# A change to a kernel

A Trainium2 kernel in raw Bass. Each change is traced through the code before it is run; then its result is given, and at the end why.

## The inputs

From the reference program:

~~~python
kernel_name = 'mk_adaln_ffn_d2_seqx_r4_a31d63'
~~~

The reference program's inputs, by name, type and shape:

~~~text
x: float32 [32, 64, 1024]
itok_B_0_15: int32 [32]
L0_cond_weights: float32 [16, 64, 64]
L0_ffn_w12: float32 [2048, 1024]
L0_ffn_b12: float32 [2048]
L0_ffn_w3: float32 [1024, 1024]
L0_ffn_b3: float32 [1024]
L1_cond_W: float32 [1024, 1024]
L1_cond_lora_A: float32 [16, 1024, 16]
L1_cond_lora_B: float32 [16, 16, 1024]
L1_ffn_W_org: float32 [1024, 1024]
L1_ffn_lora_down: float32 [8, 1024, 64]
L1_ffn_lora_up: float32 [8, 64, 1024]
L1_ffn_lora_keys: float32 [8, 128]
L1_ffn_Wq: float32 [128, 1024]
~~~

## The kernel

This version passes the check below. Parts that the changes do not touch are left out, as marked.

~~~python
from contextlib import ExitStack
import concourse.bass as bass
from concourse import mybir
from concourse.alu_op_type import AluOpType as ALU
F32 = mybir.dt.float32
F32R = mybir.dt.float32r
I32 = mybir.dt.int32
ACT = mybir.ActivationFunctionType
AX_X = mybir.AxisListType.X
P = 128
B, S, D = 32, 64, 1024
K = D // P
HALVES = 2
TOK = B * S // HALVES
TN = 512
TILES = TOK // TN
BT = TN // S
BH = TOK // S
PAIRS = BH // 2
RANK = 16
E, ER = 8, 64
KE = E * ER // P
NCOND = 16
SHARE = 6
UPGATE = 0
DOWN = UPGATE + 2 * K
LORA_A = DOWN + K
LINEAR = LORA_A + TILES
EXPERT_IN = LINEAR + K
FINAL = EXPERT_IN + KE
UNITS = FINAL + K + K // 2
USES = UNITS // 2
LOADS = USES - 1
BANK_USES = [22, 22, 21, 21, 2, 2]
FULLS = [22, 4, 21, 0, 1]
USE_UPGATE, USE_DOWN, USE_LINEAR, USE_EXPERT = 0, 8, 12, 16
USE_FINAL = [18, 18, 17, 17]
EXPERT_BANK = [0, 2, 4, 0]
EXPERT_USE = [16, 16, 1, 17]
EXPERT_FILL = [17, 17, 1, 18]
FINAL_FILL = [19, 1, 18]
KEY = 128
SCORE_SCALE = 1.0 / (S * KEY ** 0.5)
USE_XR = 0
def build(nc, x_pairs, x_t, idx, cond_w, w_upgate, b_upgate, w_down, b_down,
          w_linear, lora_a, lora_b, w_org, exp_in, exp_out, keys_t, wq_t, out_t):
    with ExitStack() as ctx:
        def sb(name, shape, dt=F32):
            return ctx.enter_context(nc.sbuf_tensor(name, shape, dt))
        def sem(name):
            return ctx.enter_context(nc.semaphore(name))
        even_hi, even_lo = sb("even_hi", [P, K, TOK], F32R), sb("even_lo", [P, K, TOK], F32R)
# ... lines 53 to 59 left out
        x_raw = sb("x_raw", [P, 2, K * P])
        gathered = sb("gathered", [P, TILES, D])
        x_slots = [x_raw[:, 0, :], x_raw[:, 1, :], gathered[:, 0, :], gathered[:, 1, :]]
        mix = sb("mix", [P, PAIRS, P])
        work = sb("work", [P, 4, TN])
        idx_sb = sb("idx_sb", [1, B + BH], I32)
        b_up_sb = sb("b_up_sb", [P, 2 * K])
# ... lines 67 to 75 left out
        coef_rows = sb("coef_rows", [BH, E, ER])
        coef = sb("coef", [P, KE, BH])
        banks = ctx.enter_context(nc.psum_tensor("banks", [P, 8, TN], F32))
        mixed = [banks[:, 4 + 2 * j:6 + 2 * j, :].rearrange("p a (c m) -> p (a c) m", m=P) for j in range(2)]
        router = banks[:, 7, :]
        small_loaded = sem("small_loaded")
        idx_loaded = sem("idx_loaded")
        mix_zeroed = sem("mix_zeroed")
        consts_made = sem("consts_made")
        raw_loaded = [sem(f"raw_loaded{s}") for s in range(2)]
        x_loaded = [sem(f"x_loaded{c}") for c in range(4)]
        a_gathered = [sem(f"a_gathered{s}") for s in range(2)]
        w_hi_done = [sem(f"w_hi_done{s}") for s in range(2)]
        w_ready = [sem(f"w_ready{s}") for s in range(2)]
        unit_done = [sem(f"unit_done{s}") for s in range(2)]
        cond_gathered = sem("cond_gathered")
        cond_begun = sem("cond_begun")
        b_gathered = sem("b_gathered")
        b_hi_done = sem("b_hi_done")
        b_split = sem("b_split")
        wq_loaded = sem("wq_loaded")
        mixed_full = [sem(f"mixed_full{j}") for j in range(2)]
        h_hi_done = sem("h_hi_done")
        h_ready = [sem(f"h_ready{j}") for j in range(2)]
        bank_full = [sem(f"bank_full{b}") for b in range(5)]
        bank_free = [sem(f"bank_free{b}") for b in range(6)]
        gated_hi_done = [sem(f"gated_hi_done{t}") for t in range(TILES)]
# ... lines 103 to 110 left out
        g_ready = [sem(f"g_ready{t}") for t in range(TILES)]
        q_full = sem("q_full")
# ... lines 113 to 118 left out
        rows_done = sem("rows_done")
        coef_full = sem("coef_full")
        coef_ready = sem("coef_ready")
        out_ready = [sem(f"out_ready{b}") for b in range(4)]
        out_stored = [sem(f"out_stored{b}") for b in range(4)]
        stored = [sem(f"stored{b}") for b in range(4)]
        passed = sem("passed")
        FIRST = 1
        def start_from_one(eng, semaphores):
            for semaphore in semaphores:
                eng.sem_inc(semaphore, FIRST)
        def wait_alone(eng, semaphore, count):
            eng.wait_ge(semaphore, count)
            eng.sem_inc(passed, 1)
        def use(h, u):
            return h * USES + u
        def load_count(h, pair, gather_seen):
            return h * LOADS + pair + 1 - gather_seen
        def tok(t):
            return slice(t * TN, (t + 1) * TN)
        def wait_group(eng, h, b, s, fills, pair):
            if b % 2 == 0:
                eng.wait_ge(bank_full[b], h * FULLS[b] + fills)
            else:
                eng.wait_ge(unit_done[s], FIRST + use(h, pair) + 1)
        def in_order(unit):
            return unit.rearrange("p k m -> p (k m)")
        def as_gathered(raw):
            return raw.rearrange("p (b k r) -> p b k r", k=K, r=RANK)
        def of_gather(unit):
            return unit.rearrange("p k (b r) -> p b k r", r=RANK)
        def chunk(buf, k, t):
            return buf[:, bass.ds(k, 1), tok(t)].rearrange("p a n -> p (a n)")
        def gather_mixing(eng, half, js, semaphore, pairs=(0, PAIRS)):
            with eng.Fori(*pairs) as pair:
                for j in js:
                    v = eng.value_load(idx_sb[0:1, bass.ds(half * BH + pair * 2 + j, 1)],
                                       min_val=0, max_val=NCOND - 1)
                    r = slice(j * S, (j + 1) * S)
                    eng.dma_start(mix[r, bass.ds(pair, 1), r].rearrange("p a m -> p (a m)"),
                                  cond_w[v]).then_inc(semaphore, 16)
        def sync_engine(sp):
            sp.dma_start(idx_sb[:, 0:B], idx).then_inc(idx_loaded, 16)
            sp.dma_start(idx_sb[:, B:B + BH], idx[:, 0:BH]).then_inc(idx_loaded, 16)
            sp.wait_ge(idx_loaded, 32)
            sp.wait_ge(mix_zeroed, 1)
            gather_mixing(sp, 0, (0, 1), cond_begun, (SHARE, PAIRS))
            def load(h, pair, s, src, seen):
                sp.wait_ge(w_ready[s], FIRST + use(h, pair))
                sp.dma_start(w_raw[:, s, :], src).then_inc(raw_loaded[s], 16)
            def half(h):
                for s in range(2):
                    load(h, UPGATE // 2, s, w_upgate[s], 0)
                wait_alone(sp, q_full, FIRST + h)
                wait_alone(sp, b_split, FIRST + h * K)
                with sp.Fori(0, PAIRS // 4) as q:
                    for c in range(4):
                        sp.wait_ge(mixed_full[c % 2], FIRST + h * (PAIRS // 2) + q * (1 + c // 2))
                        sp.dma_start(x_slots[c], x_pairs[h * PAIRS + q * 4 + c]).then_inc(x_loaded[c], 16)
                with sp.Fori(1, K) as m:
                    for s in range(2):
                        load(h, UPGATE // 2 + m, s, w_upgate[m * 2 + s], 0)
                with sp.Fori(0, K // 2) as i:
                    for s in range(2):
                        load(h, DOWN // 2 + i, s, w_down[i * 2 + s], 0)
                sp.wait_ge(idx_loaded, 32)
                for t in range(TILES):
                    wait_alone(sp, w_ready[t], FIRST + use(h, LORA_A // 2))
                    with sp.Fori(0, BT) as b:
                        v = sp.value_load(idx_sb[0:1, bass.ds(h * BH + t * BT + b, 1)],
                                          min_val=0, max_val=NCOND - 1)
                        sp.dma_start(w_raw[:, t, bass.ds(b * P, P)], lora_a[v]).then_inc(a_gathered[t], 16)
                with sp.Fori(0, K // 2) as i:
                    for s in range(2):
                        load(h, LINEAR // 2 + i, s, w_linear[i * 2 + s], 1)
                for s in range(2):
                    load(h, EXPERT_IN // 2, s, exp_in[s], 1)
                sp.wait_ge(b_split, FIRST + (h + 1) * K)
                sp.dma_start(gathered[:, 0, :], wq_t).then_inc(wq_loaded, 16)
                for s in range(2):
                    load(h, EXPERT_IN // 2 + 1, s, exp_in[2 + s], 1)
                with sp.Fori(0, 2) as q:
                    srcs = [w_org[q * 4], w_org[q * 4 + 1], exp_out[q * 2],
                            w_org[q * 4 + 2], w_org[q * 4 + 3], exp_out[q * 2 + 1]]
                    for j, src in enumerate(srcs):
                        load(h, FINAL // 2 + q * 3 + j // 2, j % 2, src, 1)
            with sp.Fori(0, HALVES) as h:
                half(h)
            load(HALVES, 0, 0, w_upgate[0], 0)
        def pool_engine(pool):
            start_from_one(pool, stored)
            pool.wait_ge(idx_loaded, 32)
            pool.wait_ge(mix_zeroed, 1)
            gather_mixing(pool, 0, (1,), cond_gathered, (0, SHARE))
            for dst, src in ((b_up_sb, b_upgate), (b_dn_sb, b_down), (keys_sb, keys_t)):
                pool.dma_start(dst[:, :], src).then_inc(small_loaded, 16)
            pool.memset(mask[:, :], 1.0).then_inc(consts_made, 1)
            pool.memset(ident[:, :], 0.0).then_inc(consts_made, 1)
            pool.wait_ge(consts_made, 2)
            pool.affine_select(out=mask[:, :], in_=mask[:, :], compare_op=ALU.is_ge, fill=0.0, base=0,
                               pattern=[[-RANK, BT]], channel_multiplier=1).then_inc(consts_made, 1)
            pool.wait_ge(consts_made, 3)
            pool.affine_select(out=mask[:, :], in_=mask[:, :], compare_op=ALU.is_ge, fill=0.0, base=RANK - 1,
                               pattern=[[RANK, BT]], channel_multiplier=-1).then_inc(consts_made, 1)
            pool.affine_select(out=ident[:, :], in_=ident[:, :], compare_op=ALU.not_equal, fill=1.0, base=0,
                               pattern=[[-1, BH]], channel_multiplier=1).then_inc(consts_made, 1)
            def load_xres(h, n, t):
                pool.dma_start(work[:, t, :], x_t[n, :, bass.ds(h * TOK + t * TN, TN)]).then_inc(
                    xres_loaded[t], 16)
            def half(h):
                for j in range(2):
                    wait_alone(pool, mixed_full[j], FIRST + (h + 1) * (PAIRS // 2))
                for b in range(BH):
                    v = pool.value_load(idx_sb[0:1, bass.ds(h * BH + b, 1)], min_val=0, max_val=NCOND - 1)
                    r = (b % BT) * RANK
                    pool.dma_start(gathered[r:r + RANK, b // BT, :], lora_b[v]).then_inc(b_gathered, 16)
                gather_mixing(pool, h + 1, (0, 1), cond_gathered)
                for t in range(TILES):
                    pool.wait_ge(bank_free[2 + t], FIRST + h * BANK_USES[2] + USE_DOWN)
                    load_xres(h, 0, t)
                with pool.Fori(0, K // 2 - 1) as i:
                    for j in range(2):
                        for t in range(TILES):
                            b = 2 * j + t
                            pool.wait_ge(bank_free[b], FIRST + h * BANK_USES[b] + USE_DOWN + i + 1)
                            load_xres(h, i * 2 + j + 1, t)
                for t in range(TILES):
                    pool.wait_ge(bank_free[t], FIRST + h * BANK_USES[t] + USE_DOWN + K // 2)
                    load_xres(h, K - 1, t)
                with pool.Fori(0, K // 2) as i:
                    for b in range(4):
                        pool.wait_ge(out_ready[b], h * (K // 2) + i + 1)
                        pool.dma_start(out_t[i * 2 + b // 2, :, bass.ds(h * TOK + (b % 2) * TN, TN)],
                                       work[:, b, :]).then_inc(out_stored[b], 16)
                    for b in range(4):
                        pool.wait_ge(out_stored[b], (h * (K // 2) + i + 1) * 16)
                        pool.sem_inc(stored[b], 1)
            with pool.Fori(0, HALVES) as h:
                half(h)
        def tensor_engine(pe):
            start_from_one(pe, unit_done + mixed_full + [q_full])
            def product(out, stat_hi, stat_lo, mov_hi, mov_lo, start, stop):
                pe.matmul(out, stat_hi, mov_hi, start=start, stop=False)
                pe.matmul(out, stat_hi, mov_lo, start=False, stop=False)
                return pe.matmul(out, stat_lo, mov_hi, start=False, stop=stop)
            def chunks(b, s, hi, lo, t, count=K, tile0=0, start=True, stop=True, last_wait=None):
                for k in range(count):
                    if k == count - 1 and last_wait is not None:
                        last_wait()
                    last = product(banks[:, b, :], w_hi[:, s, tile0 + k, :], w_lo[:, s, tile0 + k, :],
                                   hi[:, k, tok(t)], lo[:, k, tok(t)],
                                   start and k == 0, stop and k == count - 1)
                return last
            def half(h):
                wait_alone(pe, cond_gathered, (h * BH + SHARE) * 16)
                with pe.Fori(0, PAIRS // 4) as q:
                    for c in range(4):
                        j, i = c % 2, q * 2 + c // 2
                        pe.wait_ge(x_loaded[c], (h * (PAIRS // 4) + q + 1) * 16)
                        pe.wait_ge(h_ready[j], FIRST + h * (PAIRS // 2) + i)
                        matrix = mix[:, bass.ds(q * 4 + c, 1), :].rearrange("p a m -> p (a m)")
                        for k in range(K):
                            last = pe.matmul(mixed[j][:, k, :], x_slots[c][:, k * P:(k + 1) * P], matrix,
                                             start=True, stop=True)
                        last.then_inc(mixed_full[j], 1)
                with pe.Fori(0, K) as m:
                    for s in range(2):
                        pe.wait_ge(w_ready[s], FIRST + use(h, UPGATE // 2 + m) + 1)
                        for t in range(TILES):
                            b = 2 * s + t
                            for j in range(2):
                                pe.wait_ge(h_ready[j], FIRST + h * (PAIRS // 2) + (t + 1) * (PAIRS // 4))
                            pe.wait_ge(bank_free[b], FIRST + h * BANK_USES[b] + USE_UPGATE + m)
                            chunks(b, s, even_hi, even_lo, t).then_inc(unit_done[s] if t else bank_full[b], 1)
                with pe.Fori(0, K // 2) as i:
                    for s in range(2):
                        pe.wait_ge(w_ready[s], FIRST + use(h, DOWN // 2 + i) + 1)
                        for t in range(TILES):
                            b = 2 * s + t
                            pe.wait_ge(bank_free[b], FIRST + h * BANK_USES[b] + USE_DOWN + i)
                            pe.wait_ge(gated_ready[t], h * K + K - 1)
                            chunks(b, s, odd_hi, odd_lo, t,
                                   last_wait=lambda: pe.wait_ge(gated_ready[t], h * K + K),
                                   ).then_inc(unit_done[s] if t else bank_full[b], 1)
                for t in range(TILES):
                    pe.wait_ge(w_ready[t], FIRST + use(h, LORA_A // 2) + 1)
                    pe.wait_ge(x1_ready[t], h * K + K - 1)
                    chunks(4 + t, t, even_hi, even_lo, t,
                           last_wait=lambda: pe.wait_ge(x1_ready[t], h * K + K),
                           ).then_inc(unit_done[t], 1)
                with pe.Fori(0, K // 2) as i:
                    for s in range(2):
                        pe.wait_ge(w_ready[s], FIRST + use(h, LINEAR // 2 + i) + 1)
                        for t in range(TILES):
                            b = 2 * s + t
                            pe.wait_ge(bank_free[b], FIRST + h * BANK_USES[b] + USE_LINEAR + i)
                            chunks(b, s, even_hi, even_lo, t, stop=False)
                            pe.wait_ge(xr_ready[t], h + 1)
                            product(banks[:, b, :], bs[:, 0, s, t], bs[:, 1, s, t], xr[:, 0, tok(t)],
                                    xr[:, 1, tok(t)], False, True).then_inc(unit_done[s] if t else bank_full[b], 1)
                for e in range(KE):
# ... lines 320 to 340 left out
                    if e == 1:
                        pe.wait_ge(rows_done, h + 1)
                        pe.wait_ge(consts_made, 5)
                        for k in range(KE):
                            rows = coef_rows[:, 2 * k:2 * k + 2, :].rearrange("b e r -> b (e r)")
                            last = pe.matmul(router[:, 64 + k * BH:64 + (k + 1) * BH], rows, ident[:, :],
                                             start=True, stop=True)
                        last.then_inc(coef_full, 1)
                with pe.Fori(0, 2) as q:
                    for j in range(6):
                        s = j % 2
                        pe.wait_ge(w_ready[s], FIRST + use(h, FINAL // 2 + q * 3 + j // 2) + 1)
                        if j % 3 < 2:
                            for t in range(TILES):
                                b = 2 * (j % 3) + t
                                pe.wait_ge(bank_free[b], FIRST + h * BANK_USES[b] + USE_FINAL[b] + q * 2 + j // 3)
                                last = chunks(b, s, odd_hi, odd_lo, t, stop=False)
                            if t == TILES - 1:
                                last.then_inc(unit_done[s], 1)
                        else:
                            for b in range(4):
                                pe.wait_ge(g_ready[b % 2], (h + 1) * KE)
                                last = chunks(b, s, g_hi, g_lo, b % 2, count=KE, tile0=KE * (b // 2),
                                              start=False)
                                last.then_inc(unit_done[s] if b == 3 else bank_full[b], 1)
            pe.wait_ge(cond_begun, (2 * PAIRS - SHARE) * 16)
            with pe.Fori(0, HALVES) as h:
                half(h)
        def scalar_engine(act):
            def split(h, pair, s, seen=0, gather=False):
                raw = w_raw[:, s, :]
                if gather:
                    act.wait_ge(a_gathered[s], (h + 1) * BT * 16)
                else:
                    act.wait_ge(raw_loaded[s], load_count(h, pair, seen) * 16)
                act.wait_ge(unit_done[s], FIRST + use(h, pair))
                hi = w_hi[:, s, :, :]
                act.copy(of_gather(hi) if gather else in_order(hi), as_gathered(raw) if gather else raw
                         ).then_inc(w_hi_done[s], 1)
            def half(h):
                act.wait_ge(bank_free[3], FIRST + h * BANK_USES[3])
                with act.Fori(0, PAIRS // 2) as i:
                    for j in range(2):
                        act.wait_ge(mixed_full[j], FIRST + h * (PAIRS // 2) + i + 1)
                        act.copy(even_hi[:, :, bass.ds((i * 2 + j) * P, P)], mixed[j]).then_inc(h_hi_done, 1)
                for t in range(TILES):
                    act.wait_ge(stored[t], FIRST + h * (K // 2))
                act.wait_ge(small_loaded, 48)
                with act.Fori(0, K) as m:
                    split(h, UPGATE // 2 + m, 1)
                    for t in range(TILES):
                        wait_group(act, h, t, 0, USE_UPGATE + m + 1, UPGATE // 2 + m)
                        act.sem_inc(passed, 1)
                        act.activation(work[:, t, :], banks[:, t, :], ACT.Silu,
                                       bias=b_up_sb[:, bass.ds(m, 1)]).then_inc(bank_free[t], 1)
                    split(h, UPGATE // 2 + m + 1, 0)
                    for t in range(TILES):
                        act.wait_ge(bank_free[2 + t], FIRST + h * BANK_USES[2] + USE_UPGATE + m + 1)
                        act.copy(chunk(odd_hi, m, t),
                                 work[:, 2 + t, :]).then_inc(gated_hi_done[t], 1)
                def down(i, last):
                    for s in range(2):
                        if s == 0:
                            split(h, DOWN // 2 + i, 1)
                        else:
                            split(h, DOWN // 2 + i + 1, 0, gather=last)
                        for t in range(TILES):
                            b = 2 * s + t
                            act.wait_ge(bank_free[b], FIRST + h * BANK_USES[b] + USE_DOWN + i + 1)
                            act.copy(chunk(even_hi, i * 2 + s, t),
                                     work[:, 2 + t, :]).then_inc(x1_hi_done[t], 1)
# ... lines 412 to 414 left out
                def split_linear(pair, s, n):
                    act.wait_ge(unit_done[s], FIRST + use(h, pair))
                    act.copy(bs[:, 0, s], gathered[:, :, bass.ds(n * P, P)]).then_inc(b_hi_done, 1)
                    split(h, pair, s, seen=1)
# ... lines 419 to 425 left out
                def linear(i, last):
                    for s in range(2):
# ... lines 428 to 433 left out
                        for t in range(TILES):
                            b = 2 * s + t
                            wait_group(act, h, b, s, USE_LINEAR + i + 1, LINEAR // 2 + i)
                            act.copy(chunk(odd_hi, i * 2 + s, t),
                                     banks[:, b, :]).then_inc(y_hi_done[t], 1)
                with act.Fori(0, K // 2 - 1) as i:
                    linear(i, False)
# ... lines 441 to 446 left out
                def expert_hi(e):
                    for t in range(TILES):
                        b = EXPERT_BANK[e] + t
                        act.wait_ge(bank_free[b], FIRST + h * BANK_USES[b] + EXPERT_USE[e] + 1)
                        act.copy(g_hi[:, e, tok(t)], work[:, 2 + t, :]).then_inc(g_hi_done[t], 1)
                expert_hi(0)
                split(h, EXPERT_IN // 2 + 1, 1, seen=1)
# ... lines 454 to 457 left out
                with act.Fori(0, 2) as q:
                    for j in range(1, 7):
                        split(h, FINAL // 2 + q * 3 + j // 2, j % 2, seen=1)
            act.wait_ge(idx_loaded, 32)
            act.wait_ge(mix_zeroed, 1)
            gather_mixing(act, 0, (0,), cond_begun, (0, SHARE))
            split(0, 0, 0)
            with act.Fori(0, HALVES) as h:
                half(h)
        def vector_engine(dve):
            start_from_one(dve, w_ready + [b_split] + h_ready + bank_free)
            def lo(out, value, hi):
                return dve.tensor_tensor(out, value, hi.bitcast(F32), ALU.subtract)
            def split(h, pair, s, gather=False):
                dve.wait_ge(w_hi_done[s], use(h, pair) + 1)
                raw = w_raw[:, s, :]
                view, raw = (of_gather, as_gathered(raw)) if gather else (in_order, raw)
                lo(view(w_lo[:, s, :, :]), raw, view(w_hi[:, s, :, :])).then_inc(w_ready[s], 1)
            dve.memset(mix[:, :, :], 0.0).then_inc(mix_zeroed, 1)
            def half(h):
                with dve.Fori(0, PAIRS // 2) as i:
                    for j in range(2):
                        dve.wait_ge(h_hi_done, h * PAIRS + i * 2 + j + 1)
                        cols = bass.ds((i * 2 + j) * P, P)
                        lo(even_lo[:, :, cols], mixed[j], even_hi[:, :, cols]).then_inc(h_ready[j], 1)
                for t in range(TILES):
                    wait_alone(dve, stored[2 + t], FIRST + h * (K // 2))
                dve.wait_ge(small_loaded, 48)
                with dve.Fori(0, K) as m:
                    split(h, UPGATE // 2 + m, 1)
                    split(h, UPGATE // 2 + m + 1, 0)
                    for t in range(TILES):
                        dve.wait_ge(bank_free[t], FIRST + h * BANK_USES[t] + USE_UPGATE + m + 1)
                        wait_group(dve, h, 2 + t, 1, USE_UPGATE + m + 1, UPGATE // 2 + m)
                        dve.scalar_tensor_tensor(out=work[:, 2 + t, :], in0=banks[:, 2 + t, :],
                                                 scalar=b_up_sb[:, bass.ds(m + K, 1)], in1=work[:, t, :],
                                                 op0=ALU.add, op1=ALU.mult).then_inc(bank_free[2 + t], 1)
                        dve.wait_ge(gated_hi_done[t], h * K + m + 1)
                        lo(chunk(odd_lo, m, t), work[:, 2 + t, :], chunk(odd_hi, m, t)).then_inc(
                            gated_ready[t], 1)
                def down(i, last):
                    for s in range(2):
                        split(h, DOWN // 2 + i + s, 1 - s, gather=last and s == 1)
# ... lines 501 to 513 left out
                def split_linear(pair, s, n):
                    dve.wait_ge(b_hi_done, h * K + n + 1)
                    lo(bs[:, 1, s], gathered[:, :, bass.ds(n * P, P)], bs[:, 0, s]).then_inc(b_split, 1)
                    split(h, pair, s)
# ... lines 518 to 562 left out
                dve.tensor_copy(coef[:, :, :].rearrange("p k b -> p (k b)"),
                                router[:, 64:64 + KE * BH]).then_inc(coef_ready, 1)
                dve.wait_ge(coef_ready, h + 1)
                def expert(e):
                    for t in range(TILES):
                        b = EXPERT_BANK[e] + t
                        wait_group(dve, h, b, e % 2, EXPERT_FILL[e], EXPERT_IN // 2 + e // 2)
                        dve.tensor_tensor(work[:, 2 + t, :].rearrange("p (b n) -> p b n", n=S),
                                          banks[:, b, :].rearrange("p (b n) -> p b n", n=S),
                                          coef[:, e, t * BT:(t + 1) * BT].unsqueeze(2).to_broadcast([P, BT, S]),
                                          ALU.mult).then_inc(bank_free[b], 1)
                        dve.wait_ge(g_hi_done[t], h * KE + e + 1)
                        lo(g_lo[:, e, tok(t)], work[:, 2 + t, :], g_hi[:, e, tok(t)]).then_inc(g_ready[t], 1)
                expert(0)
                split(h, EXPERT_IN // 2 + 1, 1)
                expert(1)
                split(h, FINAL // 2, 0)
                expert(2)
                expert(3)
                with dve.Fori(0, 2) as q:
                    for j in range(6):
                        split(h, FINAL // 2 + q * 3 + (j + 1) // 2, (j + 1) % 2)
                        if j % 3 < 2:
                            continue
                        for b in range(4):
                            i, t = q * 2 + j // 3, b % 2
                            n = i * 2 + b // 2
                            if b < 3:
                                dve.wait_ge(bank_full[b], h * FULLS[b] + FINAL_FILL[b] + i)
                            else:
                                dve.wait_ge(unit_done[j % 2], FIRST + use(h, FINAL // 2 + q * 3 + j // 2) + 1)
                            dve.wait_ge(stored[b], FIRST + h * (K // 2) + i)
                            dve.tensor_tensor(work[:, b, :], banks[:, b, :], chunk(even_hi, n, t).bitcast(F32),
                                              ALU.add).then_inc(bank_free[b], 1)
                            dve.wait_ge(bank_free[b], FIRST + h * BANK_USES[b] + USE_FINAL[b] + i + 1)
                            dve.tensor_tensor(work[:, b, :], work[:, b, :], chunk(even_lo, n, t).bitcast(F32),
                                              ALU.add).then_inc(out_ready[b], 1)
            split(0, 0, 0)
            with dve.Fori(0, HALVES) as h:
                half(h)
        with nc.Block() as block:
            @block.sync
            def _(sp):
                sync_engine(sp)
            @block.gpsimd
            def _(pool):
                pool_engine(pool)
            @block.tensor
            def _(pe):
                tensor_engine(pe)
            @block.scalar
            def _(act):
                scalar_engine(act)
            @block.vector
            def _(dve):
                vector_engine(dve)
def kernel(x, itok_B_0_15, L0_cond_weights, L0_ffn_w12, L0_ffn_b12, L0_ffn_w3, L0_ffn_b3,
# ... lines 620 to 624 left out
    def units(w):
        w = np.asarray(w)
        n = w.shape[1] // P
        return w.reshape(-1, P, n, P).transpose(2, 1, 0, 3).reshape(n, P, -1)
# ... lines 629 to 635 left out
    ins = {
        "x_pairs": x.reshape(B // 2, P, D),
        "x_t": x.reshape(B * S, K, P).transpose(1, 2, 0),
        "idx": np.asarray(itok_B_0_15).reshape(1, B),
        "cond_w": np.asarray(L0_cond_weights),
        "w_upgate": upgate,
        "b_upgate": b12.reshape(2 * K, P).T,
        "w_down": units(np.asarray(L0_ffn_w3).T),
# ... lines 644 to 651 left out
        "wq_t": np.asarray(L1_ffn_Wq).T.reshape(K, P, KEY).transpose(1, 0, 2).reshape(P, K * KEY),
    }
    ins = {name: np.ascontiguousarray(a) for name, a in ins.items()}
    nc = bacc.Bacc("TRN2", target_bir_lowering=False, num_devices=1, dynamic_dma_scratch_size=8192)
    args = {name: nc.dram_tensor(name + "_in", a.shape, mybir.dt.from_np(a.dtype), kind="ExternalInput").ap()
            for name, a in ins.items()}
    out_t = nc.dram_tensor("out_t", (K, P, B * S), F32, kind="ExternalOutput").ap()
    build(nc, out_t=out_t, **args)
# ... lines 660 to 663 left out
~~~

## The check

Each version is built for the chip and then run in the instruction-level simulator with its race detector on. The run must end, and the outputs must be finite and agree with the reference within bounds. A version can fail by a data race, a semaphore race, a deadlock, NaN or inf, wrong values, a read of memory that it has not written, or a refusal by the build. The simulator fills memory that was never written with NaN and refuses most reads of bytes that still belong to an earlier tile.

## Change 1, to the kernel above

~~~diff
--- before.py
+++ after.py
@@ -21,7 +21,9 @@
 E, ER = 8, 64
 KE = E * ER // P
 NCOND = 16
-SHARE = 6
+SLOTS = 4
+ROUNDS = PAIRS // SLOTS
+MIXED_BANK = [4, 6, 0, 2]
 UPGATE = 0
 DOWN = UPGATE + 2 * K
 LORA_A = DOWN + K
@@ -42,7 +44,7 @@
 KEY = 128
 SCORE_SCALE = 1.0 / (S * KEY ** 0.5)
 USE_XR = 0
-def build(nc, x_pairs, x_t, idx, cond_w, w_upgate, b_upgate, w_down, b_down,
+def build(nc, x_pairs, x_t, idx, cond_t, w_upgate, b_upgate, w_down, b_down,
           w_linear, lora_a, lora_b, w_org, exp_in, exp_out, keys_t, wq_t, out_t):
     with ExitStack() as ctx:
         def sb(name, shape, dt=F32):
@@ -60,6 +62,7 @@
         x_raw = sb("x_raw", [P, 2, K * P])
         gathered = sb("gathered", [P, TILES, D])
         x_slots = [x_raw[:, 0, :], x_raw[:, 1, :], gathered[:, 0, :], gathered[:, 1, :]]
+        cond_sb = sb("cond_sb", [P, NCOND, S])
         mix = sb("mix", [P, PAIRS, P])
         work = sb("work", [P, 4, TN])
         idx_sb = sb("idx_sb", [1, B + BH], I32)
@@ -76,7 +79,7 @@
         coef_rows = sb("coef_rows", [BH, E, ER])
         coef = sb("coef", [P, KE, BH])
         banks = ctx.enter_context(nc.psum_tensor("banks", [P, 8, TN], F32))
-        mixed = [banks[:, 4 + 2 * j:6 + 2 * j, :].rearrange("p a (c m) -> p (a c) m", m=P) for j in range(2)]
+        mixed = [banks[:, b:b + 2, :].rearrange("p a (c m) -> p (a c) m", m=P) for b in MIXED_BANK]
         router = banks[:, 7, :]
         small_loaded = sem("small_loaded")
         idx_loaded = sem("idx_loaded")
@@ -88,15 +91,15 @@
         w_hi_done = [sem(f"w_hi_done{s}") for s in range(2)]
         w_ready = [sem(f"w_ready{s}") for s in range(2)]
         unit_done = [sem(f"unit_done{s}") for s in range(2)]
-        cond_gathered = sem("cond_gathered")
-        cond_begun = sem("cond_begun")
+        cond_loaded = sem("cond_loaded")
+        mix_made = [sem(f"mix_made{j}") for j in range(2)]
         b_gathered = sem("b_gathered")
         b_hi_done = sem("b_hi_done")
         b_split = sem("b_split")
         wq_loaded = sem("wq_loaded")
-        mixed_full = [sem(f"mixed_full{j}") for j in range(2)]
+        mixed_full = [sem(f"mixed_full{c}") for c in range(SLOTS)]
         h_hi_done = sem("h_hi_done")
-        h_ready = [sem(f"h_ready{j}") for j in range(2)]
+        h_ready = [sem(f"h_ready{c}") for c in range(SLOTS)]
         bank_full = [sem(f"bank_full{b}") for b in range(5)]
         bank_free = [sem(f"bank_free{b}") for b in range(6)]
         gated_hi_done = [sem(f"gated_hi_done{t}") for t in range(TILES)]
@@ -119,7 +122,7 @@
         rows_done = sem("rows_done")
         coef_full = sem("coef_full")
         coef_ready = sem("coef_ready")
-        out_ready = [sem(f"out_ready{b}") for b in range(4)]
+        x1_summed = sem("x1_summed")
         out_stored = [sem(f"out_stored{b}") for b in range(4)]
         stored = [sem(f"stored{b}") for b in range(4)]
         passed = sem("passed")
@@ -149,32 +152,31 @@
             return unit.rearrange("p k (b r) -> p b k r", r=RANK)
         def chunk(buf, k, t):
             return buf[:, bass.ds(k, 1), tok(t)].rearrange("p a n -> p (a n)")
-        def gather_mixing(eng, half, js, semaphore, pairs=(0, PAIRS)):
-            with eng.Fori(*pairs) as pair:
-                for j in js:
-                    v = eng.value_load(idx_sb[0:1, bass.ds(half * BH + pair * 2 + j, 1)],
-                                       min_val=0, max_val=NCOND - 1)
-                    r = slice(j * S, (j + 1) * S)
-                    eng.dma_start(mix[r, bass.ds(pair, 1), r].rearrange("p a m -> p (a m)"),
-                                  cond_w[v]).then_inc(semaphore, 16)
+        def make_mixing(eng, copy, half, j):
+            rows = slice(j * S, (j + 1) * S)
+            with eng.Fori(0, PAIRS) as pair:
+                v = eng.value_load(idx_sb[0:1, bass.ds(half * BH + pair * 2 + j, 1)],
+                                   min_val=0, max_val=NCOND - 1)
+                copy(mix[rows, bass.ds(pair, 1), rows].rearrange("p a m -> p (a m)"),
+                     cond_sb[rows, bass.ds(v, 1), :].rearrange("p a m -> p (a m)")).then_inc(mix_made[j], 1)
         def sync_engine(sp):
             sp.dma_start(idx_sb[:, 0:B], idx).then_inc(idx_loaded, 16)
             sp.dma_start(idx_sb[:, B:B + BH], idx[:, 0:BH]).then_inc(idx_loaded, 16)
-            sp.wait_ge(idx_loaded, 32)
-            sp.wait_ge(mix_zeroed, 1)
-            gather_mixing(sp, 0, (0, 1), cond_begun, (SHARE, PAIRS))
             def load(h, pair, s, src, seen):
                 sp.wait_ge(w_ready[s], FIRST + use(h, pair))
                 sp.dma_start(w_raw[:, s, :], src).then_inc(raw_loaded[s], 16)
             def half(h):
+                def load_x(q):
+                    for c in range(SLOTS):
+                        sp.wait_ge(mixed_full[c], FIRST + h * ROUNDS + q)
+                        sp.dma_start(x_slots[c], x_pairs[h * PAIRS + q * SLOTS + c]).then_inc(x_loaded[c], 16)
+                wait_alone(sp, q_full, FIRST + h)
+                wait_alone(sp, b_split, FIRST + h * K)
+                load_x(0)
                 for s in range(2):
                     load(h, UPGATE // 2, s, w_upgate[s], 0)
-                wait_alone(sp, q_full, FIRST + h)
-                wait_alone(sp, b_split, FIRST + h * K)
-                with sp.Fori(0, PAIRS // 4) as q:
-                    for c in range(4):
-                        sp.wait_ge(mixed_full[c % 2], FIRST + h * (PAIRS // 2) + q * (1 + c // 2))
-                        sp.dma_start(x_slots[c], x_pairs[h * PAIRS + q * 4 + c]).then_inc(x_loaded[c], 16)
+                for q in range(1, ROUNDS):
+                    load_x(q)
                 with sp.Fori(1, K) as m:
                     for s in range(2):
                         load(h, UPGATE // 2 + m, s, w_upgate[m * 2 + s], 0)
@@ -207,9 +209,6 @@
             load(HALVES, 0, 0, w_upgate[0], 0)
         def pool_engine(pool):
             start_from_one(pool, stored)
-            pool.wait_ge(idx_loaded, 32)
-            pool.wait_ge(mix_zeroed, 1)
-            gather_mixing(pool, 0, (1,), cond_gathered, (0, SHARE))
             for dst, src in ((b_up_sb, b_upgate), (b_dn_sb, b_down), (keys_sb, keys_t)):
                 pool.dma_start(dst[:, :], src).then_inc(small_loaded, 16)
             pool.memset(mask[:, :], 1.0).then_inc(consts_made, 1)
@@ -226,13 +225,14 @@
                 pool.dma_start(work[:, t, :], x_t[n, :, bass.ds(h * TOK + t * TN, TN)]).then_inc(
                     xres_loaded[t], 16)
             def half(h):
-                for j in range(2):
-                    wait_alone(pool, mixed_full[j], FIRST + (h + 1) * (PAIRS // 2))
+                wait_alone(pool, mixed_full[SLOTS - 1], FIRST + (h + 1) * ROUNDS)
                 for b in range(BH):
                     v = pool.value_load(idx_sb[0:1, bass.ds(h * BH + b, 1)], min_val=0, max_val=NCOND - 1)
                     r = (b % BT) * RANK
                     pool.dma_start(gathered[r:r + RANK, b // BT, :], lora_b[v]).then_inc(b_gathered, 16)
-                gather_mixing(pool, h + 1, (0, 1), cond_gathered)
+                for j in range(2):
+                    make_mixing(pool, pool.tensor_copy, h + 1, j)
+                    wait_alone(pool, mix_made[j], (h + 2) * PAIRS)
                 for t in range(TILES):
                     pool.wait_ge(bank_free[2 + t], FIRST + h * BANK_USES[2] + USE_DOWN)
                     load_xres(h, 0, t)
@@ -247,12 +247,14 @@
                     load_xres(h, K - 1, t)
                 with pool.Fori(0, K // 2) as i:
                     for b in range(4):
-                        pool.wait_ge(out_ready[b], h * (K // 2) + i + 1)
+                        pool.wait_ge(bank_free[b], FIRST + h * BANK_USES[b] + USE_FINAL[b] + i + 1)
                         pool.dma_start(out_t[i * 2 + b // 2, :, bass.ds(h * TOK + (b % 2) * TN, TN)],
                                        work[:, b, :]).then_inc(out_stored[b], 16)
                     for b in range(4):
                         pool.wait_ge(out_stored[b], (h * (K // 2) + i + 1) * 16)
                         pool.sem_inc(stored[b], 1)
+            pool.wait_ge(consts_made, 5)
+            pool.wait_ge(idx_loaded, 32)
             with pool.Fori(0, HALVES) as h:
                 half(h)
         def tensor_engine(pe):
@@ -270,24 +272,31 @@
                                    start and k == 0, stop and k == count - 1)
                 return last
             def half(h):
-                wait_alone(pe, cond_gathered, (h * BH + SHARE) * 16)
-                with pe.Fori(0, PAIRS // 4) as q:
-                    for c in range(4):
-                        j, i = c % 2, q * 2 + c // 2
-                        pe.wait_ge(x_loaded[c], (h * (PAIRS // 4) + q + 1) * 16)
-                        pe.wait_ge(h_ready[j], FIRST + h * (PAIRS // 2) + i)
-                        matrix = mix[:, bass.ds(q * 4 + c, 1), :].rearrange("p a m -> p (a m)")
+                with pe.Fori(0, ROUNDS) as q:
+                    for c in range(SLOTS):
+                        for j in range(2):
+                            pe.wait_ge(mix_made[j], h * PAIRS + q * SLOTS + c + 1)
+                        pe.wait_ge(x_loaded[c], (h * ROUNDS + q + 1) * 16)
+                        pe.wait_ge(h_ready[c], FIRST + h * ROUNDS + q)
+                        if MIXED_BANK[c] < 4:
+                            for b in (MIXED_BANK[c], MIXED_BANK[c] + 1):
+                                pe.wait_ge(bank_free[b], FIRST + h * BANK_USES[b])
+                        matrix = mix[:, bass.ds(q * SLOTS + c, 1), :].rearrange("p a m -> p (a m)")
                         for k in range(K):
-                            last = pe.matmul(mixed[j][:, k, :], x_slots[c][:, k * P:(k + 1) * P], matrix,
+                            last = pe.matmul(mixed[c][:, k, :], x_slots[c][:, k * P:(k + 1) * P], matrix,
                                              start=True, stop=True)
-                        last.then_inc(mixed_full[j], 1)
+                        last.then_inc(mixed_full[c], 1)
+                for c in range(SLOTS):
+                    count = ROUNDS if MIXED_BANK[c] == 0 else ROUNDS // TILES
+                    wait_alone(pe, h_ready[c], FIRST + h * ROUNDS + count)
                 with pe.Fori(0, K) as m:
                     for s in range(2):
                         pe.wait_ge(w_ready[s], FIRST + use(h, UPGATE // 2 + m) + 1)
                         for t in range(TILES):
                             b = 2 * s + t
-                            for j in range(2):
-                                pe.wait_ge(h_ready[j], FIRST + h * (PAIRS // 2) + (t + 1) * (PAIRS // 4))
+                            if t == 1:
+                                for c in range(SLOTS):
+                                    pe.wait_ge(h_ready[c], FIRST + (h + 1) * ROUNDS)
                             pe.wait_ge(bank_free[b], FIRST + h * BANK_USES[b] + USE_UPGATE + m)
                             chunks(b, s, even_hi, even_lo, t).then_inc(unit_done[s] if t else bank_full[b], 1)
                 with pe.Fori(0, K // 2) as i:
@@ -363,7 +372,7 @@
                                 last = chunks(b, s, g_hi, g_lo, b % 2, count=KE, tile0=KE * (b // 2),
                                               start=False)
                                 last.then_inc(unit_done[s] if b == 3 else bank_full[b], 1)
-            pe.wait_ge(cond_begun, (2 * PAIRS - SHARE) * 16)
+            pe.wait_ge(mix_zeroed, 2)
             with pe.Fori(0, HALVES) as h:
                 half(h)
         def scalar_engine(act):
@@ -378,11 +387,11 @@
                 act.copy(of_gather(hi) if gather else in_order(hi), as_gathered(raw) if gather else raw
                          ).then_inc(w_hi_done[s], 1)
             def half(h):
-                act.wait_ge(bank_free[3], FIRST + h * BANK_USES[3])
-                with act.Fori(0, PAIRS // 2) as i:
-                    for j in range(2):
-                        act.wait_ge(mixed_full[j], FIRST + h * (PAIRS // 2) + i + 1)
-                        act.copy(even_hi[:, :, bass.ds((i * 2 + j) * P, P)], mixed[j]).then_inc(h_hi_done, 1)
+                act.wait_ge(x1_summed, FIRST + h * 2 * K)
+                with act.Fori(0, ROUNDS) as q:
+                    for c in range(SLOTS):
+                        act.wait_ge(mixed_full[c], FIRST + h * ROUNDS + q + 1)
+                        act.copy(even_hi[:, :, bass.ds((q * SLOTS + c) * P, P)], mixed[c]).then_inc(h_hi_done, 1)
                 for t in range(TILES):
                     act.wait_ge(stored[t], FIRST + h * (K // 2))
                 act.wait_ge(small_loaded, 48)
@@ -458,14 +467,16 @@
                 with act.Fori(0, 2) as q:
                     for j in range(1, 7):
                         split(h, FINAL // 2 + q * 3 + j // 2, j % 2, seen=1)
+            for j in range(2):
+                act.dma_start(cond_sb[j * S:(j + 1) * S, :, :], cond_t).then_inc(cond_loaded, 16)
             act.wait_ge(idx_loaded, 32)
-            act.wait_ge(mix_zeroed, 1)
-            gather_mixing(act, 0, (0,), cond_begun, (0, SHARE))
+            act.wait_ge(cond_loaded, 32)
+            make_mixing(act, act.copy, 0, 0)
             split(0, 0, 0)
             with act.Fori(0, HALVES) as h:
                 half(h)
         def vector_engine(dve):
-            start_from_one(dve, w_ready + [b_split] + h_ready + bank_free)
+            start_from_one(dve, w_ready + [b_split, x1_summed] + h_ready + bank_free)
             def lo(out, value, hi):
                 return dve.tensor_tensor(out, value, hi.bitcast(F32), ALU.subtract)
             def split(h, pair, s, gather=False):
@@ -473,13 +484,17 @@
                 raw = w_raw[:, s, :]
                 view, raw = (of_gather, as_gathered(raw)) if gather else (in_order, raw)
                 lo(view(w_lo[:, s, :, :]), raw, view(w_hi[:, s, :, :])).then_inc(w_ready[s], 1)
-            dve.memset(mix[:, :, :], 0.0).then_inc(mix_zeroed, 1)
+            dve.memset(mix[0:S, :, S:P], 0.0).then_inc(mix_zeroed, 1)
+            dve.memset(mix[S:P, :, 0:S], 0.0).then_inc(mix_zeroed, 1)
+            dve.wait_ge(idx_loaded, 32)
+            dve.wait_ge(cond_loaded, 32)
+            make_mixing(dve, dve.tensor_copy, 0, 1)
             def half(h):
-                with dve.Fori(0, PAIRS // 2) as i:
-                    for j in range(2):
-                        dve.wait_ge(h_hi_done, h * PAIRS + i * 2 + j + 1)
-                        cols = bass.ds((i * 2 + j) * P, P)
-                        lo(even_lo[:, :, cols], mixed[j], even_hi[:, :, cols]).then_inc(h_ready[j], 1)
+                with dve.Fori(0, ROUNDS) as q:
+                    for c in range(SLOTS):
+                        dve.wait_ge(h_hi_done, h * PAIRS + q * SLOTS + c + 1)
+                        cols = bass.ds((q * SLOTS + c) * P, P)
+                        lo(even_lo[:, :, cols], mixed[c], even_hi[:, :, cols]).then_inc(h_ready[c], 1)
                 for t in range(TILES):
                     wait_alone(dve, stored[2 + t], FIRST + h * (K // 2))
                 dve.wait_ge(small_loaded, 48)
@@ -579,24 +594,28 @@
                 split(h, FINAL // 2, 0)
                 expert(2)
                 expert(3)
+                for t in range(TILES):
+                    wait_alone(dve, g_ready[t], (h + 1) * KE)
                 with dve.Fori(0, 2) as q:
                     for j in range(6):
                         split(h, FINAL // 2 + q * 3 + (j + 1) // 2, (j + 1) % 2)
+                        i = q * 2 + j // 3
+                        if j % 3 == 0:
+                            for b in range(4):
+                                n, t = i * 2 + b // 2, b % 2
+                                dve.wait_ge(stored[b], FIRST + h * (K // 2) + i)
+                                dve.tensor_tensor(work[:, b, :], chunk(even_hi, n, t).bitcast(F32),
+                                                  chunk(even_lo, n, t).bitcast(F32), ALU.add).then_inc(x1_summed, 1)
                         if j % 3 < 2:
                             continue
                         for b in range(4):
-                            i, t = q * 2 + j // 3, b % 2
-                            n = i * 2 + b // 2
                             if b < 3:
                                 dve.wait_ge(bank_full[b], h * FULLS[b] + FINAL_FILL[b] + i)
                             else:
                                 dve.wait_ge(unit_done[j % 2], FIRST + use(h, FINAL // 2 + q * 3 + j // 2) + 1)
-                            dve.wait_ge(stored[b], FIRST + h * (K // 2) + i)
-                            dve.tensor_tensor(work[:, b, :], banks[:, b, :], chunk(even_hi, n, t).bitcast(F32),
+                            dve.wait_ge(x1_summed, FIRST + h * 2 * K + i * 4 + b + 1)
+                            dve.tensor_tensor(work[:, b, :], banks[:, b, :], work[:, b, :],
                                               ALU.add).then_inc(bank_free[b], 1)
-                            dve.wait_ge(bank_free[b], FIRST + h * BANK_USES[b] + USE_FINAL[b] + i + 1)
-                            dve.tensor_tensor(work[:, b, :], work[:, b, :], chunk(even_lo, n, t).bitcast(F32),
-                                              ALU.add).then_inc(out_ready[b], 1)
             split(0, 0, 0)
             with dve.Fori(0, HALVES) as h:
                 half(h)
@@ -637,7 +656,7 @@
         "x_pairs": x.reshape(B // 2, P, D),
         "x_t": x.reshape(B * S, K, P).transpose(1, 2, 0),
         "idx": np.asarray(itok_B_0_15).reshape(1, B),
-        "cond_w": np.asarray(L0_cond_weights),
+        "cond_t": np.asarray(L0_cond_weights).transpose(1, 0, 2),
         "w_upgate": upgate,
         "b_upgate": b12.reshape(2 * K, P).T,
         "w_down": units(np.asarray(L0_ffn_w3).T),
@@ -652,7 +671,7 @@
         "wq_t": np.asarray(L1_ffn_Wq).T.reshape(K, P, KEY).transpose(1, 0, 2).reshape(P, K * KEY),
     }
     ins = {name: np.ascontiguousarray(a) for name, a in ins.items()}
-    nc = bacc.Bacc("TRN2", target_bir_lowering=False, num_devices=1, dynamic_dma_scratch_size=8192)
+    nc = bacc.Bacc("TRN2", target_bir_lowering=False, num_devices=1, dynamic_dma_scratch_size=4096)
     args = {name: nc.dram_tensor(name + "_in", a.shape, mybir.dt.from_np(a.dtype), kind="ExternalInput").ap()
             for name, a in ins.items()}
     out_t = nc.dram_tensor("out_t", (K, P, B * S), F32, kind="ExternalOutput").ap()
~~~

### Trace

1. Hunks in order.
 - Constants: `SHARE` goes; `SLOTS = 4`, `ROUNDS = PAIRS // SLOTS`, `MIXED_BANK = [4, 6, 0, 2]`. TOK = 1024, BH = 16, PAIRS = 8, ROUNDS = 2.
 - Memory: `cond_sb` [128, 16, 64] F32; four `mixed` views over all eight PSUM banks.
 - Semaphores: `cond_loaded`, `mix_made[2]` and `x1_summed` are new; `mixed_full` and `h_ready` grow to four; `cond_gathered`, `cond_begun` and `out_ready` go.
 - `make_mixing` replaces DMA gathers with engine copies.
 - SP: `load_x(0)` moves before the first weight loads.
 - Pool: one `mixed_full` wait, copies for half h+1, output stores keyed on `bank_free`.
 - PE: mixing over four slots, new waits, upgate waits rearranged.
 - ACT: `cond_t` loads, mixing j=0, `x1_summed` wait.
 - DVE: two memsets, mixing j=1, x1 sums made early in `work`.
 - Host: `cond_t` transposed; DMA scratch 8192 to 4096.

2. Space. `cond_sb` adds 16*64*4 = 4096 bytes per partition; scratch gives back 8192-4096 = 4096. Net change is 0 bytes. Is the smaller scratch enough? Pool no longer issues the mixing gathers; its largest printed transfer is 128 rows of 2 KiB, 8 data descriptors per engine a side by the swizzle in the Trainium skill's "DMA: Bandwidth & Descriptors". Small against 4 KiB. Semaphores: 6 go, 8 come.

3. Who fills `mix` before PE reads it? The memsets cover `mix[0:S, :, S:P]` and `mix[S:P, :, 0:S]`; ACT writes rows 0-63, columns 0-63; DVE writes rows 64-127, columns 64-127. The four quadrants are disjoint and complete. PE has `pe.wait_ge(mix_zeroed, 2)` and, for pair q*4+c, both `mix_made[j]` at h*8+q*4+c+1: first 1, pair 4 gives 5, last 8. Each j has one writer in half 0.
 Source: `cond_t[p, v, m]` equals `cond_w[v, p, m]`, so `cond_sb[rows, v, :]` holds the row formerly gathered. ACT and DVE wait `idx_loaded` 32 and `cond_loaded` 32, the sum of two DMAs. Operands are SBUF at partition 0 or 64 on both sides, one input each.

4. Pool rewrites `mix` for half 1. Does a PE read remain? Pool waits `mixed_full[3]` at FIRST+2 = 3, raised by the last matmul of q=1, c=3. The Trainium skill's "TensorE: Matmul & The Clock Gate" says matmuls complete in program order, so slots 0-2 are read as well, and `gathered` may take lora_b. Pool has no own wait on `cond_loaded`; the chain `mixed_full[3]` from PE, `mix_made` from ACT, `cond_loaded` supplies it.
 Counts: Pool raises 8 to 16 in half 0, and PE half 1 waits 9 to 16. In Pool half 1 the raises 17 to 24 begin only after `mixed_full[3]` >= 5, past every PE wait. Pool waits 16, then 24. Index reads reach half 2, entries 32-47 of the 48 in `idx_sb`. No wait is open to two writers at once.

5. Banks at half 0, q=0: slots 0 to 3 write 4-5, 6-7, 0-1, 2-3. At q=1 PE waits `h_ready[c]` at 2, raised by DVE's subtract, which itself waited `h_hi_done` (0*8 + c + 1 in round 0) from ACT's copy. Both readers are done. ACT on slot c+1 and DVE on slot c touch different banks.
 Upgate then uses bank 0 at t=0. Is slot 2's second round still there? For c=2 `count` is 2, so `wait_alone` needs h_ready[2] = 3. Other slots need 2, which covers pairs 0-3, columns 0-511 = tok(0). At t=1 all four need FIRST+2 before bank 1, and banks 2 and 3 follow in PE order. Closed.

6. Banks at half 1. For 0-3 PE waits `bank_free[b]` at FIRST+22 or FIRST+21; bank 0 counts 8+4+4+2+4 = 22, the last being the final add. For 4-7 there is no direct wait, and `load_x(0)` now precedes the weight loads. Could router or expert data be overwritten? SP first issued half 0's last load: pair 24, s=1, waiting `w_ready[1]` >= 25, so DVE has finished pair 23's split. That is at q=1, j=2 of the final loop, after `expert(3)` and the router copy. The `x_loaded` wait then carries that to PE. Bank 4's and bank 7's printed reads are behind it. Some reads of 4-7 are in left-out lines (441-446, 518-562); all DVE reads there precede `expert(0)` in its stream.

7. SP order and deadlock. ACT's trailing split of use 25, s=0, needs `load(1, 0, 0)`, now behind `load_x(0)`. That waits `q_full` 2, `b_split` 9 and `mixed_full` 3, all met without that split. `load_x(1)` waits `mixed_full` 4, which needs PE's half 1 round 0; both pair-0 loads are already issued, so half 0 can end. In half 0, PE's first mixing round needs only x, `mix_zeroed`, `mix_made` and DVE's starts; the second also needs `h_ready[c]` at 2. ACT's `split(0, 0, 0)` needs a load that SP issues without waiting for mixing. No cycle.

8. x1 sums. At j=0 (i=0) and j=3 (i=1), b = 0..3 writes `work[:, b, :]`. Are expert readers still using work 2 and 3? DVE waited `g_hi_done` for ACT's copy, and the added `g_ready[t]` at (h+1)*4 covers its own subtract. Work 0 and 1 have no printed reader between the down phase and the first x1 sums.
 The in-place add waits `x1_summed` at 1+h*16+i*4+b+1: first 2, i=1, b=2 gives 8, last of half 0 is 17. It takes one PSUM and one SBUF input, legal on DVE. The sums' two SBUF inputs both start at partition 0.
 For i=1, DVE waits `stored[b]` at FIRST+1, raised after Pool's i=0 stores. Pool needs all four `bank_free` adds of i=0, issued at j=2, before j=3. No cycle. Pool's store waits `bank_free[0]` at 1+18+1 = 20, now raised by the add that completes `work`; formerly a second add followed.

9. Reuse of even buffers. ACT in half 1 waits `x1_summed` >= 17: all 16 sums have read both even_hi and even_lo. DVE's new even_lo writes follow `h_hi_done`, after that wait. PE's lora and linear reads precede its mixing, whose `mixed_full` ACT awaits. `work` in half 1 is guarded by `stored` = 5 on ACT and DVE. Values: the sum (hi+lo)+bank differs from (bank+hi)+lo only by rounding.

10. Forecast. The riskiest new access is PE's use of banks 0-3 for mixing between the final adds and upgate; it is closed by `pe.wait_ge(bank_free[b], FIRST + h * BANK_USES[b])` on entry and, on exit, by `wait_alone(pe, h_ready[c], FIRST + h * ROUNDS + count)` for banks 0 and 1 and by the waits on all four `h_ready[c]` at t=1 for banks 2 and 3. No printed line leaves a fault open. Residual risk lies in left-out users of `x_raw`, banks 4-7 and work 0-1. A pass is expected.

Verdict before the run: it passes the check (chance of passing: 86 in 100).

### Result

The version passed the check.

## Why change 1 passed

A near version failed with a data race:

~~~text
RaceCondition: Serialization hazard (Pool instruction with Q7 core 4 reading SBUF partitions 64-79 then Pool instruction with Q7 core 0 reading SBUF partitions 64-79): the earlier instruction is Pool instruction #12 and engine Pool is only synchronized with Pool instructions through #11 when the current instruction issues; two Q7 cores both reading, or both writing, the same 16 SBUF partitions at the same time can corrupt data and hang the Pool engine (seen on trn2 hardware). Make the Pool engine wait for the earlier instruction's completion before it issues the current one.
Earlier instruction:
[cut]
~~~

From that version to this one:

~~~diff
--- before.py
+++ after.py
@@ -233,4 +233,5 @@
                 for j in range(2):
                     make_mixing(pool, pool.tensor_copy, h + 1, j)
+                    wait_alone(pool, mix_made[j], (h + 2) * PAIRS)
                 for t in range(TILES):
                     pool.wait_ge(bank_free[2 + t], FIRST + h * BANK_USES[2] + USE_DOWN)
@@ -253,4 +254,5 @@
                         pool.wait_ge(out_stored[b], (h * (K // 2) + i + 1) * 16)
                         pool.sem_inc(stored[b], 1)
+            pool.wait_ge(consts_made, 5)
             pool.wait_ge(idx_loaded, 32)
             with pool.Fori(0, HALVES) as h:
@@ -593,4 +595,6 @@
                 expert(2)
                 expert(3)
+                for t in range(TILES):
+                    wait_alone(dve, g_ready[t], (h + 1) * KE)
                 with dve.Fori(0, 2) as q:
                     for j in range(6):
~~~

The place most easily broken is Pool's own instruction stream in `make_mixing(pool, pool.tensor_copy, h + 1, j)`. With j=0 the operands start at partition 0 (rows 0-63); with j=1 they start at partition 64 (rows 64-127). Pool's Q7 cores are counted from the operand's start partition, so for j=1 core 0 serves partitions 64-79. In a 128-partition instruction, such as the constant setup on `mask`, core 4 serves those partitions.

The message states the rule: two Q7 cores must not both read, or both write, the same 16 partitions at once, and Pool must wait for the earlier instruction to complete. Its pair is core 4, then core 0, on 64-79, with the earlier instruction at Pool #12 and synchronization only through #11. That fits a full-height constant instruction followed by a j=1 copy. The instruction text is cut, but the printed lines leave the second `affine_select` on `mask`: the memsets read nothing, the first `affine_select` is awaited by `pool.wait_ge(consts_made, 3)`, and `ident` meets the BH = 16 rows of `coef_rows` in its matmul, so it does not reach partitions 64-79.

`pool.wait_ge(consts_made, 5)` covers all five constant instructions before `half`. `wait_alone(pool, mix_made[j], (h + 2) * PAIRS)` completes each group of copies before Pool goes on, at 16 for h=0 and 24 for h=1. The near version lacked both. Which of the two alone clears this message is not run. The added `g_ready` waits concern DVE and are not tied to this message.

On a chip. No chip run of this version is shown, and a pass in the simulator leaves that open.

The trace in hindsight. Steps 3 to 9 closed the buffer, bank and count risks, but none examined two Pool instructions serving the same partitions through different Q7 cores. Step 4 recounted the Pool waits ("Pool waits 16, then 24") only as semaphore counts, and no step treated `pool.wait_ge(consts_made, 5)`. Steps 6 and 8 rested partly on left-out lines; the pass settles those in the simulator.

To carry over. When Pool compute instructions start at different partitions, count Q7 cores from each start and check that Pool waits for the earlier instruction's completion before another core takes the same 16 partitions, where both read or both write them.
